# Visit counting and the set-up of the scatter loop on the Vector engine in product_edges

A Trainium2 kernel in raw Bass, reviewed for correctness before it was run.

## The reference

~~~python
import numpy as np
import jax
import jax.numpy as jnp
def _softmax(x, axis=-1):
    return jax.nn.softmax(x, axis=axis)
def _gelu(x):
    return jax.nn.gelu(x, approximate=True)
def _silu(x):
    return jax.nn.silu(x)
def _sigmoid(x):
    return jax.nn.sigmoid(x)
def _layernorm(x, axis=-1, eps=1e-05):
    m = jnp.mean(x, axis=axis, keepdims=True)
    v = jnp.var(x, axis=axis, keepdims=True)
    return (x - m) / jnp.sqrt(v + eps)
def _scatter_add(tgt, idx, src, axis=0):
    return tgt.at[idx].add(src)
def _segment_sum(src, seg, n):
    return jax.ops.segment_sum(src, seg, n)
kernel_name = 'mk_gnn_resnorm_d2_gnn_r8_2baa54'
def setup_inputs(seed: int=0):
    np.random.seed(seed)
    _w = jnp.asarray
    def _rec_inputs():
        import jax
        import jax.numpy as jnp
        _gk = jax.random.key(seed)
        x = -0.0003713 + 1 * jax.random.normal(jax.random.fold_in(_gk, 1), (12500, 128), jnp.float32)
        _s = jax.random.randint(jax.random.fold_in(_gk, 2), (200000,), 0, 12500, jnp.int32)
        _d = jax.random.randint(jax.random.fold_in(_gk, 3), (200000,), 0, 12500, jnp.int32)
        _loop = jnp.arange(12500, dtype=jnp.int32)
        src = jnp.concatenate([_s, _d, _loop])
        dst = jnp.concatenate([_d, _s, _loop])
        _o = jnp.argsort(dst, stable=True)
        src = src[_o]
        dst = dst[_o]
        edge_attr_4 = 0.00109026 + 0.999989 * jax.random.normal(jax.random.fold_in(_gk, 12), (412500, 4), jnp.float32)
        edge_attr_64 = 0.000103221 + 1.00003 * jax.random.normal(jax.random.fold_in(_gk, 13), (412500, 64), jnp.float32)
        node_vec1 = jax.random.uniform(jax.random.fold_in(_gk, 15), (12500, 1), jnp.float32, 0.0, 1)
        return (x, src, dst, edge_attr_4, edge_attr_64, node_vec1)
    x, src, dst, edge_attr_4, edge_attr_64, node_vec1 = _rec_inputs()
    def _L0_gnn_setup():
        import jax, jax.numpy as jnp
        import numpy as np
        N = 12500
        E = 200000
        D_IN = 128
        D_H = 128
        PROP_STEP = 2
        def _degree_norms(src, dst):
            ones = jnp.ones((src.shape[0],), dtype=jnp.float32)
            deg_out = jax.ops.segment_sum(ones, src, num_segments=N)
            deg_in = jax.ops.segment_sum(ones, dst, num_segments=N)
            dout = jnp.maximum(deg_out, 1.0) ** (-0.5)
            din = jnp.maximum(deg_in, 1.0) ** (-0.5)
            return (dout, din)
        def _gcn_conv(x, src, dst, dout, din, W, b):
            m = (x * dout[:, None])[src]
            agg = jax.ops.segment_sum(m, dst, num_segments=N)
            return agg * din[:, None] @ W + b
        key = jax.random.key(seed)
        k = jax.random.split(key, 6)
        in_feat = jax.random.normal(k[0], (N, D_IN), dtype=jnp.float32)
        edge_index = jax.random.randint(k[1], (2, E), 0, N, dtype=jnp.int64)
        s1 = 1.0 / np.sqrt(D_IN)
        s2 = 1.0 / np.sqrt(D_H)
        W1 = jax.random.normal(k[2], (D_IN, D_H), dtype=jnp.float32) * s1
        b1 = jnp.zeros((D_H,), dtype=jnp.float32)
        W2 = jax.random.normal(k[3], (D_H, D_H), dtype=jnp.float32) * s2
        b2 = jnp.zeros((D_H,), dtype=jnp.float32)
        return {'in_feat': in_feat, 'edge_index': edge_index, 'W1': W1, 'b1': b1, 'W2': W2, 'b2': b2}
    _L0_gnn_all = _L0_gnn_setup()
    _L0_gnn_in = {k: v for k, v in _L0_gnn_all.items() if k in ('W1', 'b1', 'W2', 'b2')}
    del _L0_gnn_all
    def _L1_gnn_setup():
        import jax, jax.numpy as jnp
        import numpy as np
        MUL = 32
        N_NODES = 6250
        N_EDGES = 100000
        NUM_NEIGHBORS = 16.0
        SQRT3 = 3.0 ** 0.5
        SILU_NORM = 1.679
        def split_irreps(x):
            x0 = x[..., :MUL]
            x1 = x[..., MUL:].reshape(x.shape[:-1] + (MUL, 3))
            return (x0, x1)
        def merge_irreps(x0, x1):
            return jnp.concatenate([x0, x1.reshape(x1.shape[:-2] + (MUL * 3,))], axis=-1)
        def fctp_scalar(x0, x1, a, W0, W1, fan_in):
            s = a / jnp.sqrt(jnp.asarray(fan_in, x0.dtype))
            o0 = x0 @ W0 * s
            o1 = jnp.einsum('nud,uw->nwd', x1, W1) * s[..., None]
            return (o0, o1)
        key = jax.random.key(seed)
        ks = jax.random.split(key, 17)
        inp = dict(node_input=jax.random.normal(ks[0], (N_NODES, 4 * MUL), jnp.float32), node_attr=jnp.ones((N_NODES, 1), jnp.float32), edge_src=jax.random.randint(ks[1], (N_EDGES,), 0, N_NODES), edge_dst=jax.random.randint(ks[2], (N_EDGES,), 0, N_NODES), edge_attr=jax.random.normal(ks[3], (N_EDGES, 4), jnp.float32), edge_scalars=jax.random.normal(ks[4], (N_EDGES, 64), jnp.float32))
        p = lambda k, sh: jax.random.normal(k, sh, jnp.float32)
        inp.update(W_sc0=p(ks[5], (MUL, MUL)), W_sc1=p(ks[6], (MUL, MUL)), W_l1_0=p(ks[7], (MUL, MUL)), W_l1_1=p(ks[8], (MUL, MUL)), W_fc1=p(ks[9], (64, 64)), W_fc2=p(ks[10], (64, 4 * MUL)), W_l2_A0=p(ks[11], (MUL, MUL)), W_l2_B0=p(ks[12], (MUL, MUL)), W_l2_C1=p(ks[13], (MUL, MUL)), W_l2_D1=p(ks[14], (MUL, MUL)), W_l3_A=p(ks[15], (MUL, 1)), W_l3_B=p(ks[16], (MUL, 1)))
        return inp
    _L1_gnn_all = _L1_gnn_setup()
    _L1_gnn_in = {k: v for k, v in _L1_gnn_all.items() if k in ('W_sc0', 'W_sc1', 'W_l1_0', 'W_l1_1', 'W_fc1', 'W_fc2', 'W_l2_A0', 'W_l2_B0', 'W_l2_C1', 'W_l2_D1', 'W_l3_A', 'W_l3_B')}
    del _L1_gnn_all
    return {'x': x, 'src': src, 'dst': dst, 'edge_attr_4': edge_attr_4, 'edge_attr_64': edge_attr_64, 'node_vec1': node_vec1, 'L0_gnn_W1': _L0_gnn_in['W1'], 'L0_gnn_b1': _L0_gnn_in['b1'], 'L0_gnn_W2': _L0_gnn_in['W2'], 'L0_gnn_b2': _L0_gnn_in['b2'], 'L1_gnn_W_sc0': _L1_gnn_in['W_sc0'], 'L1_gnn_W_sc1': _L1_gnn_in['W_sc1'], 'L1_gnn_W_l1_0': _L1_gnn_in['W_l1_0'], 'L1_gnn_W_l1_1': _L1_gnn_in['W_l1_1'], 'L1_gnn_W_fc1': _L1_gnn_in['W_fc1'], 'L1_gnn_W_fc2': _L1_gnn_in['W_fc2'], 'L1_gnn_W_l2_A0': _L1_gnn_in['W_l2_A0'], 'L1_gnn_W_l2_B0': _L1_gnn_in['W_l2_B0'], 'L1_gnn_W_l2_C1': _L1_gnn_in['W_l2_C1'], 'L1_gnn_W_l2_D1': _L1_gnn_in['W_l2_D1'], 'L1_gnn_W_l3_A': _L1_gnn_in['W_l3_A'], 'L1_gnn_W_l3_B': _L1_gnn_in['W_l3_B']}
def reference(x, src, dst, edge_attr_4, edge_attr_64, node_vec1, L0_gnn_W1, L0_gnn_b1, L0_gnn_W2, L0_gnn_b2, L1_gnn_W_sc0, L1_gnn_W_sc1, L1_gnn_W_l1_0, L1_gnn_W_l1_1, L1_gnn_W_fc1, L1_gnn_W_fc2, L1_gnn_W_l2_A0, L1_gnn_W_l2_B0, L1_gnn_W_l2_C1, L1_gnn_W_l2_D1, L1_gnn_W_l3_A, L1_gnn_W_l3_B):
    import jax
    import jax.numpy as jnp
    def _L0_gnn_ref(in_feat, edge_index, W1, b1, W2, b2):
        import jax, jax.numpy as jnp
        import numpy as np
        N = 12500
        E = 200000
        D_IN = 128
        D_H = 128
        PROP_STEP = 2
        def _degree_norms(src, dst):
            ones = jnp.ones((src.shape[0],), dtype=jnp.float32)
            deg_out = jax.ops.segment_sum(ones, src, num_segments=N)
            deg_in = jax.ops.segment_sum(ones, dst, num_segments=N)
            dout = jnp.maximum(deg_out, 1.0) ** (-0.5)
            din = jnp.maximum(deg_in, 1.0) ** (-0.5)
            return (dout, din)
        def _gcn_conv(x, src, dst, dout, din, W, b):
            m = (x * dout[:, None])[src]
            agg = jax.ops.segment_sum(m, dst, num_segments=N)
            return agg * din[:, None] @ W + b
        src, dst = (edge_index[0], edge_index[1])
        dout, din = _degree_norms(src, dst)
        h = _gcn_conv(in_feat, src, dst, dout, din, W1, b1)
        for _ in range(1, PROP_STEP):
            h = _gcn_conv(h, src, dst, dout, din, W2, b2)
        return h
    def _L1_gnn_ref(node_input, node_attr, edge_src, edge_dst, edge_attr, edge_scalars, W_sc0, W_sc1, W_l1_0, W_l1_1, W_fc1, W_fc2, W_l2_A0, W_l2_B0, W_l2_C1, W_l2_D1, W_l3_A, W_l3_B):
        import jax, jax.numpy as jnp
        import numpy as np
        MUL = 32
        N_NODES = 6250
        N_EDGES = 100000
        NUM_NEIGHBORS = 16.0
        SQRT3 = 3.0 ** 0.5
        SILU_NORM = 1.679
        def split_irreps(x):
            x0 = x[..., :MUL]
            x1 = x[..., MUL:].reshape(x.shape[:-1] + (MUL, 3))
            return (x0, x1)
        def merge_irreps(x0, x1):
            return jnp.concatenate([x0, x1.reshape(x1.shape[:-2] + (MUL * 3,))], axis=-1)
        def fctp_scalar(x0, x1, a, W0, W1, fan_in):
            s = a / jnp.sqrt(jnp.asarray(fan_in, x0.dtype))
            o0 = x0 @ W0 * s
            o1 = jnp.einsum('nud,uw->nwd', x1, W1) * s[..., None]
            return (o0, o1)
        n = node_input.shape[0]
        x0, x1 = split_irreps(node_input)
        h = SILU_NORM * jax.nn.silu(edge_scalars @ (W_fc1 / 8.0))
        weight = h @ (W_fc2 / 8.0)
        sc0, sc1 = fctp_scalar(x0, x1, node_attr, W_sc0, W_sc1, MUL)
        f0, f1 = fctp_scalar(x0, x1, node_attr, W_l1_0, W_l1_1, MUL)
        g0 = f0[edge_src]
        g1 = f1[edge_src]
        e0 = edge_attr[:, :1]
        e1 = edge_attr[:, 1:]
        wA, wC, wD, wB = (weight[:, :MUL], weight[:, MUL:2 * MUL], weight[:, 2 * MUL:3 * MUL], weight[:, 3 * MUL:])
        outA = wA * g0 * e0
        outB = wB * jnp.einsum('euk,ek->eu', g1, e1) / SQRT3
        outC = (wC * g0)[..., None] * e1[:, None, :]
        outD = wD[..., None] * g1 * e0[..., None]
        seg = lambda v: jax.ops.segment_sum(v, edge_dst, num_segments=n)
        inv = 1.0 / jnp.sqrt(jnp.asarray(NUM_NEIGHBORS, node_input.dtype))
        mA, mB, mC, mD = (seg(outA) * inv, seg(outB) * inv, seg(outC) * inv, seg(outD) * inv)
        s = node_attr / 8.0
        c0 = (mA @ W_l2_A0 + mB @ W_l2_B0) * s
        c1 = (jnp.einsum('nud,uw->nwd', mC, W_l2_C1) + jnp.einsum('nud,uw->nwd', mD, W_l2_D1)) * s[..., None]
        angle = 0.1 * (mA @ W_l3_A + mB @ W_l3_B) * s
        cos, sin = (jnp.cos(angle), jnp.sin(angle))
        return cos * merge_irreps(sc0, sc1) + sin * merge_irreps(c0, c1)
    edge_index = jnp.stack([src, dst])
    x = _layernorm(x + _L0_gnn_ref(x, edge_index, L0_gnn_W1, L0_gnn_b1, L0_gnn_W2, L0_gnn_b2), axis=-1)
    x = _layernorm(x + _L1_gnn_ref(x, node_vec1, src, dst, edge_attr_4, edge_attr_64, L1_gnn_W_sc0, L1_gnn_W_sc1, L1_gnn_W_l1_0, L1_gnn_W_l1_1, L1_gnn_W_fc1, L1_gnn_W_fc2, L1_gnn_W_l2_A0, L1_gnn_W_l2_B0, L1_gnn_W_l2_C1, L1_gnn_W_l2_D1, L1_gnn_W_l3_A, L1_gnn_W_l3_B), axis=-1)
    return x
_drawn_inputs = setup_inputs
def setup_inputs(seed=0):
    import zlib
    import numpy as np
    out = dict(_drawn_inputs(seed))
    spreads = {'L0_gnn_b1': (0.0, 0.1), 'L0_gnn_b2': (0.0, 0.1)}
    factors = {'edge_attr_4': 2.798,
     'edge_attr_64': 2.788,
     'L1_gnn_W_l1_0': 3.378,
     'L1_gnn_W_l1_1': 3.021,
     'L1_gnn_W_fc1': 2.822,
     'L1_gnn_W_fc2': 2.771,
     'L1_gnn_W_l2_A0': 7.547,
     'L1_gnn_W_l2_B0': 8.0,
     'L1_gnn_W_l2_C1': 4.421,
     'L1_gnn_W_l2_D1': 4.667,
     'L1_gnn_W_l3_A': 4.381,
     'L1_gnn_W_l3_B': 2.967,
     'L1_gnn_W_sc0': 5.346,
     'L1_gnn_W_sc1': 3.109}
    for name, (base, spread) in spreads.items():
        noise = np.random.default_rng([zlib.crc32(name.encode()), seed]).standard_normal(out[name].shape)
        drawn = base * np.exp(spread * noise) if base else spread * noise
        out[name] = jnp.asarray(drawn.astype(out[name].dtype))
    for name, factor in factors.items():
        out[name] = (out[name] * factor).astype(out[name].dtype)
    return out
~~~

## The kernel before

This version passed the check below.

Parts that the change does not touch are left out, as marked.

~~~python
from contextlib import ExitStack
import numpy as np
import concourse.bass as bass
from concourse import mybir
from concourse.alu_op_type import AluOpType as ALU
ACT = mybir.ActivationFunctionType
AX = mybir.AxisListType
F32 = mybir.dt.float32
BF16 = mybir.dt.bfloat16
I32 = mybir.dt.int32
I16 = mybir.dt.int16
F16 = mybir.dt.float16
P = 128
N = 12500
E = 412500
D = 128
MUL = 32
ES = 64
NB = -(-N // P)
TAIL = N - (NB - 1) * P
T = 8
GE = P * T
NG = -(-E // GE)
SLOTS = 8
FAR = 1 << 14
WIDE = 64
HID = T // 2 * P
PACK = HID + T * 4 + 2 * T
TC = -(-NG // P)
QB = 4
NQ = (NB - 1) // QB
PEELED = 8
AHEAD = 4
assert PEELED % AHEAD == 0 and NQ % AHEAD == 0
EPS = 1e-5
HI = NB
WIN = 5
WCOLS = WIN * HI
NW = N // WIN
WG = -(-NW // P)
BLK = 250
NBLK = N // BLK
BWIN = BLK // WIN
ROW = 32
MARKS = 4
STAGED = 2 * P // ROW
RT = -(-(NG * GE) // (P * P)) * P
ROWS = RT * MARKS
assert NBLK * BLK == N and BWIN * WIN == BLK and BWIN % 2 == 0 and WCOLS <= 512
BATCH = 4
RING = 2 * BATCH * 2
PAIRS = 3
LAG = 2
HALF = HI // 2
PART = 10
SPAN = 2 * BLK
NSPAN = N // SPAN
HCH = 7
NHC = HI // HCH
XSLOTS = 4
ASLOTS = 6
assert NBLK % PART == 0 and PART % 2 == 0 and NHC * HCH == HI and HALF * 2 == HI and NW % BATCH == 0
K_MSG = 1.679 / 8.0 / 4.0 / 8.0
K_DOT = K_MSG / 3.0 ** 0.5
K_F = 1.0 / 32.0 ** 0.5
PI = float(np.pi)
SINE_END = 3.1415925
ROUND = 1.5 * 2.0 ** 23
TAU_A = 6.28125
TAU_B = float(np.float32(np.floor((2 * np.pi - TAU_A) * 2.0 ** 21) / 2.0 ** 21))
TAU_C = float(np.float32(2 * np.pi - TAU_A - TAU_B))
# ... lines 72 to 112 left out
def worked_out(engine, reg, value):
    if isinstance(value, int):
        return value
    engine.reg_mov(reg, value)
    return reg
class Bounds:
# ... lines 119 to 129 left out
class Constants:
    def __init__(self, nc, ctx, c, w):
        self.c, self.w, self.n_loads = c, w, 0
        def sb(name, shape, dt=F32):
            return ctx.enter_context(nc.sbuf_tensor(name, shape, dt))
        def sem(name):
            c.past_semaphores.append(ctx.enter_context(nc.semaphore(name)))
# ... lines 137 to 227 left out
class BoundsTable:
    def __init__(self, nc, ctx, c, dst_groups, bounds_dram, base_dram):
        self.nc = nc
        self.c, self.dst_groups, self.bounds_dram, self.base_dram = c, dst_groups, bounds_dram, base_dram
        def sb(name, shape, dt=F32):
            return ctx.enter_context(nc.sbuf_tensor(name, shape, dt))
        def sem(name):
            c.past_semaphores.append(ctx.enter_context(nc.semaphore(name)))
# ... lines 236 to 271 left out
def find_windows(nc, c, w, edge_rows, marks, dst_groups, node_vec, bounds_dram, base_dram, degree_dram, lo_pair, key_t):
    ctx = ExitStack()
    with ctx:
        def sem(n):
            c.past_semaphores.append(ctx.enter_context(nc.semaphore("w_" + n)))
# ... lines 277 to 280 left out
        def sb(n, shape, dt=F32):
            return ctx.enter_context(nc.sbuf_tensor("w_" + n, shape, dt))
        WP = WG * P
        MC = RT // P
        EW = STAGED * ROW
# ... lines 286 to 306 left out
        lo = sb("lo", [P, 2, EW])
        rel = sb("rel", [P, 2, EW], BF16)
        rel_hi = sb("rel_hi", [P, 2, EW])
        key = sb("key", [P, 2, EW])
# ... lines 311 to 318 left out
        vec_turned = ctx.enter_context(nc.psum_tensor("w_vec_turned", [P, 512], F32))
        quads = ctx.enter_context(nc.psum_tensor("w_quads", [P, 512], F32))
        all_edges = ctx.enter_context(nc.psum_tensor("w_all", [P, 512], F32))
        turned = [ctx.enter_context(nc.psum_tensor(f"w_turned{i}", [P, 2, 2, P], F32)) for i in range(2)]
# ... lines 323 to 328 left out
        LINKS = 4
        with nc.Block() as block:
# ... lines 331 to 367 left out
            def _(dve):
# ... lines 369 to 406 left out
                def split_group(j):
# ... lines 408 to 416 left out
                    dve.tensor_scalar(by_row(lo_i), src, P - 1, None, ALU.bitwise_and).then_inc(chain, 1)
                    dve.tensor_scalar(by_row(rel), dst, own[:, j:j + 1], None, ALU.subtract)
                    dve.tensor_scalar(by_row(rel_hi), dst, own[:, j:j + 1], float(HI), ALU.subtract, ALU.mult
                                      ).then_inc(taken, 1)
# ... lines 421 to 423 left out
                    dve.tensor_tensor(key[:, b], rel_hi[:, b], hi_i[:, b], ALU.add).then_inc(split, 1)
                    dve.tensor_tensor(hit[:, b], rel[:, b, None, :].to_broadcast([P, WIN, EW]), column[:], ALU.is_equal
                                      ).then_inc(chain, 1)
                    dve.wait_ge(chain, n + 3)
# ... lines 428 to 471 left out
def count_edges(nc, c, lo_pair, key_t, a_dram):
    ctx = ExitStack()
    with ctx:
        def sb(n, shape, dt=F32):
            return ctx.enter_context(nc.sbuf_tensor("a_" + n, shape, dt))
        def sem(n):
            c.past_semaphores.append(ctx.enter_context(nc.semaphore("a_" + n)))
# ... lines 479 to 486 left out
        sums = ctx.enter_context(nc.psum_tensor("a_sums", [P, 2 * PAIRS, 512], F32))
        over_d = ctx.enter_context(nc.psum_tensor("a_over_d", [P, 2, 512], F32))
# ... lines 489 to 570 left out
def norm_degrees(nc, c, edges, degree_dram):
    ctx = ExitStack()
    with ctx:
        def sb(n, shape, dt=F32):
            return ctx.enter_context(nc.sbuf_tensor("s_" + n, shape, dt))
        def sem(n):
            return ctx.enter_context(nc.semaphore("s_" + n))
# ... lines 578 to 589 left out
        counts = ctx.enter_context(nc.psum_tensor("s_counts", [P, 2, 512], F32))
        turned = ctx.enter_context(nc.psum_tensor("s_turned", [P, 512], F32))
# ... lines 592 to 594 left out
        LINKS = 3
# ... lines 596 to 660 left out
def convolve_counts(nc, c, name, table, a_dram, acc, scaled=None):
    ctx = ExitStack()
    with ctx:
        def sb(n, shape, dt=F32):
            return ctx.enter_context(nc.sbuf_tensor(f"{name}_{n}", shape, dt))
        def sem(n):
            return ctx.enter_context(nc.semaphore(f"{name}_{n}"))
# ... lines 668 to 671 left out
        sums = [ctx.enter_context(nc.psum_tensor(f"{name}_sums{i}", [P, 2, BLK], F32)) for i in range(2)]
# ... lines 673 to 788 left out
def convolve_rest(nc, c, name, table, edges, acc):
    ctx = ExitStack()
    with ctx:
        def sb(n, shape, dt=F32):
            return ctx.enter_context(nc.sbuf_tensor(f"{name}_{n}", shape, dt))
        def sem(n):
            return ctx.enter_context(nc.semaphore(f"{name}_{n}"))
        ends = sb("ends", [P, 2 * T], I32)
        rows = sb("rows", [P, T, D])
        near = sb("near", [P, T])
        rel = sb("rel", [P, T])
        hot = sb("hot", [P, T, WIDE])
        flat = acc[:].rearrange("p b n -> p (b n)")
        sums = ctx.enter_context(nc.psum_tensor(f"{name}_sums", [P, 512], F32))
        ends_landed, rows_landed, rel_ready, hot_ready, sums_ready, sums_added, group_past = [
            sem(n) for n in ("ends_landed", "rows_landed", "rel_ready", "hot_ready", "sums_ready", "sums_added",
                             "group_past")]
        def groups(engine, label):
# ... lines 807 to 809 left out
        with nc.Block() as block:
# ... lines 811 to 828 left out
            def _(dve):
                dve.sem_inc(group_past, 1)
                visits = dve.alloc_register(f"{name}_dve_visits")
                rels = dve.alloc_register(f"{name}_dve_rels")
                first, past = [dve.alloc_register(f"{name}_dve_{n}") for n in ("first", "past")]
                dve.reg_mov(visits, 0)
                dve.reg_mov(rels, 0)
                with groups(dve, "dve") as g:
                    dve.wait_ge(ends_landed, dve.snap(g * 16 + 16))
                    dve.tensor_scalar(rel[:], ends[:, T:2 * T], c.base[:, bass.ds(g, 1)], c.ok_far[:, 0:1],
                                      ALU.subtract, ALU.add).then_inc(rel_ready, 1)
                    dve.reg_add(rels, rels, 1)
                    dve.load([first, past], c.bounds[0:1, bass.ds(g * 2, 2)])
                    with dve.Fori(first, past, WIDE) as node:
                        at = dve.snap(node, min_val=0, max_val=N - 1)
                        dve.wait_ge(rel_ready, rels)
                        dve.tensor_tensor(hot[:], c.iota[:, None, 0:WIDE].to_broadcast([P, T, WIDE]),
                                          rel[:, :, None].to_broadcast([P, T, WIDE]), ALU.is_equal).then_inc(hot_ready, 1)
                        dve.reg_add(visits, visits, 1)
                        dve.wait_ge(hot_ready, visits)
                        dve.tensor_scalar(rel[:], rel[:], float(-WIDE), None, ALU.add).then_inc(rel_ready, 1)
                        dve.reg_add(rels, rels, 1)
                        dve.wait_ge(sums_ready, visits)
                        dve.tensor_tensor(flat[:, bass.ds(at, WIDE)], flat[:, bass.ds(at, WIDE)], sums[:, 0:WIDE], ALU.add
                                          ).then_inc(sums_added, 1)
                        dve.wait_ge(sums_added, visits)
                    dve.sem_inc(group_past, 1)
            @block.tensor
            def _(pe):
                visits = pe.alloc_register(f"{name}_pe_visits")
                first, past = [pe.alloc_register(f"{name}_pe_{n}") for n in ("first", "past")]
                pe.reg_mov(visits, 1)
                with groups(pe, "pe") as g:
                    rows_due = pe.snap(g * (16 * T) + 16 * T)
                    pe.load([first, past], c.bounds[0:1, bass.ds(g * 2, 2)])
                    with pe.Fori(first, past, WIDE):
                        pe.wait_ge(rows_landed, rows_due)
                        pe.wait_ge(hot_ready, visits)
                        for t in range(T):
                            mm = pe.matmul(sums[:, 0:WIDE], rows[:, t, :], hot[:, t, :], start=t == 0, stop=t == T - 1)
                        mm.then_inc(sums_ready, 1)
                        pe.reg_add(visits, visits, 1)
def first_nodes(nc, c, acc, table):
    ctx = ExitStack()
    with ctx:
        agg = ctx.enter_context(nc.sbuf_tensor("n1_agg", [P, 2, QB, P], F32))
        bias = ctx.enter_context(nc.sbuf_tensor("n1_bias", [P, 2, QB, D], F32))
        out = ctx.enter_context(nc.sbuf_tensor("n1_out", [P, 2, QB, D], F32))
        prod = [ctx.enter_context(nc.psum_tensor(f"n1_prod{b}", [P, QB, D], F32)) for b in range(2)]
        agg_ready, prod_ready, bias_ready, made = [
            ctx.enter_context(nc.semaphore("n1_" + n)) for n in ("agg_ready", "prod_ready", "bias_ready", "made")]
        stored = [ctx.enter_context(nc.semaphore(f"n1_stored{i}")) for i in range(2)]
# ... lines 881 to 934 left out
class Norm:
    def __init__(self, nc, ctx, name):
        sb = lambda n, shape: ctx.enter_context(nc.sbuf_tensor(name + n, shape, F32))
# ... lines 938 to 988 left out
def second_nodes(nc, c, x, acc, x1_dram, table, skip_dram):
    ctx = ExitStack()
    with ctx:
        def sb(n, shape):
            return ctx.enter_context(nc.sbuf_tensor("n2_" + n, shape, F32))
        def sem(n):
            return ctx.enter_context(nc.semaphore("n2_" + n))
# ... lines 996 to 1003 left out
        prod = [ctx.enter_context(nc.psum_tensor(f"n2_prod{b}", [P, QB, D], F32)) for b in range(2)]
        turned = ctx.enter_context(nc.psum_tensor("n2_turned", [P, QB, P], F32))
        both = [ctx.enter_context(nc.psum_tensor(f"n2_both{b}", [P, QB, 2 * D], F32)) for b in range(2)]
# ... lines 1007 to 1127 left out
def product_edges(nc, c, table, packed, acc):
    ctx = ExitStack()
    with ctx:
        def sb(n, shape, dt=F32):
            return ctx.enter_context(nc.sbuf_tensor("t_" + n, shape, dt))
        def ps(n, shape=(P, 512)):
            return ctx.enter_context(nc.psum_tensor("t_" + n, list(shape), F32))
        def sem(n):
            return ctx.enter_context(nc.semaphore("t_" + n))
        group = sb("group", [P, SLOTS, PACK])
        rows = sb("rows", [P, SLOTS, T, D])
        hidden = sb("hidden", [P, HID])
        ad = sb("ad", [P, 2, T, 2 * MUL])
        cg = sb("cg", [P, T, MUL])
        ge = sb("ge", [P, T, 3, MUL])
        dot = sb("dot", [P, T, MUL])
        msg_ad = sb("msg_ad", [P, 2, T, D])
        msg_bc = sb("msg_bc", [P, 2, T, D])
        rel = sb("rel", [P, T])
        hot = sb("hot", [P, T, WIDE])
        sums = ps("sums", (P, 4, P))
        layer1 = [ps(f"layer1{i}") for i in range(2)]
        weight = [ps(f"weight{i}", (P, T, 4 * MUL)) for i in range(2)]
        loaded = [sem(f"loaded{i}") for i in range(SLOTS)]
        rows_landed = [sem(f"rows_landed{i}") for i in range(SLOTS)]
        layer1_ready, hidden_ready, weight_ready, ad_ready, ge_ready, cg_ready, dot_ready, msg_ready = [
            sem(n) for n in ("layer1_ready", "hidden_ready", "weight_ready", "ad_ready", "ge_ready", "cg_ready",
                             "dot_ready", "msg_ready")]
        rel_set, rel_ready, hot_ready, sums_ready, sums_added = [
            sem(n) for n in ("rel_set", "rel_ready", "hot_ready", "sums_ready", "sums_added")]
        flat = acc[:].rearrange("p h b n -> p h (b n)")
        def ends_of(slot):
            return group[:, slot, HID + 4 * T:PACK].bitcast(I32)
        def attrs_of(slot):
            return group[:, slot, HID:HID + 4 * T].rearrange("p (t k) -> p t k", k=4)
        def in_range(g):
            return not isinstance(g, int) or g < NG
        with nc.Block() as block:
            @block.sync
            def _(sp):
                past = sp.alloc_register("t_sp_past")
                sp.reg_mov(past, 0)
                def body(g, slot, r):
                    if later(g, SLOTS):
                        sp.reg_add(past, past, 1)
                        sp.wait_ge(msg_ready, past)
                    sp.dma_start(group[:, slot, :], packed[bass.ds(g, 1)].rearrange("a p e -> p (a e)")
                                 ).then_inc(loaded[slot], 16)
                split_groups(sp, body)
            @block.gpsimd
            def _(pool):
                landed, past = pool.alloc_register("t_pool_landed"), pool.alloc_register("t_pool_past")
                pool.reg_mov(landed, 0)
                pool.reg_mov(past, 0)
                def body(g, slot, r):
                    if slot == 0:
                        pool.reg_add(landed, landed, 16)
                    if later(g, SLOTS):
                        pool.reg_add(past, past, 1)
                    pool.wait_ge(loaded[0], 16)
                    pool.wait_ge(loaded[slot], landed)
                    if later(g, SLOTS):
                        pool.wait_ge(msg_ready, past)
                    for t in range(T):
                        pool.indirect_dma_start(
                            out=rows[:, slot, t, :], out_offset=None, in_=table,
                            in_offset=bass.IndirectOffsetOnAxis(ap=ends_of(slot)[:, t:t + 1], axis=0),
                        ).then_inc(rows_landed[slot], 16)
                split_groups(pool, body)
            @block.scalar
            def _(act):
                now = act.alloc_register("t_act_now")
                act.reg_mov(now, 1)
                def hide(slot):
                    act.wait_ge(layer1_ready, now)
                    act.activation(hidden[:], layer1[slot % 2][:], ACT.Silu, scale=0.125).then_inc(hidden_ready, 1)
                def scale_ad(slot):
                    act.wait_ge(weight_ready, now)
                    for t in range(T):
                        mul = act.activation(ad[:, slot % 2, t], weight[slot % 2][:, t, 0:2 * MUL], ACT.Copy,
                                             scale=attrs_of(slot)[:, t, 0:1])
                    mul.then_inc(ad_ready, 1)
                hide(0)
                scale_ad(0)
                act.reg_add(now, now, 1)
                hide(1)
                def body(g, slot, r):
                    if in_range(g + 1):
                        scale_ad((slot + 1) % SLOTS)
                    if in_range(g + 2):
                        act.reg_add(now, now, 1)
                        hide(slot)
                split_groups(act, body)
            @block.tensor
            def _(pe):
                now, landed, visits = [pe.alloc_register(f"t_pe_{n}") for n in ("now", "landed", "visits")]
                bounds = Bounds(pe, "t_pe_bound", c)
                bounds.load(0, 0)
                pe.reg_mov(now, 1)
                pe.reg_mov(landed, 16)
                pe.reg_mov(visits, 1)
                def layer_1(slot):
                    pe.wait_ge(loaded[slot], landed)
                    pe.matmul(layer1[slot % 2][:], c.w_fc1[:], group[:, slot, 0:HID], start=True, stop=True
                              ).then_inc(layer1_ready, 1)
                def layer_2(b):
                    pe.wait_ge(hidden_ready, now)
                    for j in range(T // 2):
                        mm = pe.matmul(weight[b][:, 2 * j:2 * j + 2, :], hidden[:, j * P:(j + 1) * P],
                                       c.w_fc2[:], start=True, stop=True)
                    mm.then_inc(weight_ready, 1)
                layer_1(0)
                layer_1(1)
                layer_2(0)
                def body(g, slot, r):
                    first, past = bounds.of(slot)
                    if in_range(g + 1):
                        pe.reg_add(now, now, 1)
                        layer_2((slot + 1) % 2)
                    bounds.load_next(g, slot)
                    if in_range(g + 2):
                        if (slot + 2) % SLOTS == 0:
                            pe.reg_add(landed, landed, 16)
                        layer_1((slot + 2) % SLOTS)
                    with pe.Fori(first, past, WIDE):
                        pe.reg_add(visits, visits, 1)
                        pe.wait_ge(hot_ready, visits)
                        for h, msg in enumerate((msg_ad, msg_bc)):
                            for t in range(T):
                                mm = pe.matmul(sums[:, 0, h * WIDE:(h + 1) * WIDE], msg[:, slot % 2, t, :],
                                               hot[:, t, :], start=t == 0, stop=t == T - 1)
                        mm.then_inc(sums_ready, 1)
                split_groups(pe, body)
            @block.vector
            def _(dve):
                dve.memset(acc[:, 0], 0.0)
                dve.memset(acc[:, 1], 0.0)
                dve.memset(sums[:], 0.0).then_inc(sums_ready, 1)
                dve.memset(hot[:], 0.0).then_inc(hot_ready, 1)
                now, landed, visits, before = [dve.alloc_register(f"t_dve_{n}")
                                               for n in ("now", "landed", "visits", "before")]
                bounds = Bounds(dve, "t_dve_bound", c)
                bounds.load(0, 0)
                for reg in (now, landed, before):
                    dve.reg_mov(reg, 0)
                dve.reg_mov(visits, 1)
                def add_sums():
                    at = dve.snap(before, min_val=0, max_val=N - 1)
                    both = sums[:, 0, :].rearrange("p (h n) -> p h n", h=2)
                    dve.wait_ge(sums_ready, visits)
                    dve.wait_ge(hot_ready, visits)
                    dve.tensor_tensor(flat[:, :, bass.ds(at, WIDE)], flat[:, :, bass.ds(at, WIDE)], both, ALU.add
                                      ).then_inc(sums_added, 1)
                def messages(g, slot):
                    b = slot % 2
                    w = weight[b]
                    e1 = attrs_of(slot)[:, :, 1:4]
                    g0 = rows[:, slot, :, 0:MUL]
                    g1 = rows[:, slot, :, MUL:D].rearrange("p t (k u) -> p t k u", k=3)
                    wide = [P, T, 3, MUL]
                    if slot == 0:
                        dve.reg_add(landed, landed, 16 * T)
                    dve.reg_add(now, now, 1)
                    dve.wait_ge(rows_landed[slot], landed)
                    dve.tensor_tensor(ge[:], g1, e1[:, :, :, None].to_broadcast(wide), ALU.mult).then_inc(ge_ready, 1)
                    dve.wait_ge(hot_ready, visits)
                    dve.tensor_scalar(rel[:], ends_of(slot)[:, T:2 * T], c.base[:, bass.ds(g, 1)], float(WIDE),
                                      ALU.subtract, ALU.add).then_inc(rel_set, 1)
                    dve.wait_ge(ad_ready, now)
                    dve.tensor_tensor(cg[:], w[:, :, 2 * MUL:3 * MUL], g0, ALU.mult).then_inc(cg_ready, 1)
                    dve.tensor_tensor(msg_ad[:, b, :, MUL:D].rearrange("p t (k u) -> p t k u", k=3),
                                      ad[:, b, :, None, MUL:2 * MUL].to_broadcast(wide), g1, ALU.mult)
                    dve.tensor_tensor(msg_ad[:, b, :, 0:MUL], ad[:, b, :, 0:MUL], g0, ALU.mult)
                    dve.wait_ge(ge_ready, now)
                    dve.tensor_reduce(dot[:], ge[:].rearrange("p t k u -> p t u k"), AX.X, ALU.add
                                      ).then_inc(dot_ready, 1)
                    dve.wait_ge(cg_ready, now)
                    dve.tensor_tensor(msg_bc[:, b, :, MUL:D].rearrange("p t (k u) -> p t k u", k=3),
                                      cg[:, :, None, :].to_broadcast(wide),
                                      e1[:, :, :, None].to_broadcast(wide), ALU.mult)
                    dve.wait_ge(dot_ready, now)
                    dve.tensor_tensor(msg_bc[:, b, :, 0:MUL], w[:, :, 3 * MUL:4 * MUL], dot[:], ALU.mult
                                      ).then_inc(msg_ready, 1)
                def body(g, slot, r):
                    first, past = bounds.of(slot)
                    messages(g, slot)
                    bounds.load_next(g, slot)
                    with dve.Fori(first, past, WIDE) as node:
                        add_sums()
                        dve.wait_ge(rel_set, now)
                        dve.tensor_scalar(rel[:], rel[:], float(-WIDE), None, ALU.add).then_inc(rel_ready, 1)
                        dve.wait_ge(sums_added, visits)
                        dve.reg_mov(before, node)
                        dve.wait_ge(rel_ready, visits)
                        dve.tensor_tensor(hot[:], c.iota[:, None, 0:WIDE].to_broadcast([P, T, WIDE]),
                                          rel[:, :, None].to_broadcast([P, T, WIDE]), ALU.is_equal
                                          ).then_inc(hot_ready, 1)
                        dve.reg_add(visits, visits, 1)
                split_groups(dve, body)
                add_sums()
def last_nodes(nc, c, acc, x1_dram, skip_dram, out_dram):
    ctx = ExitStack()
    with ctx:
        def sb(n, shape):
            return ctx.enter_context(nc.sbuf_tensor("n3_" + n, shape, F32))
        def sem(n):
            return ctx.enter_context(nc.semaphore("n3_" + n))
        W = D + 1
        agg = sb("agg", [P, 2, 2, QB, P])
        x1 = sb("x1", [P, AHEAD, QB, D])
        skip = sb("skip", [P, AHEAD, QB, D])
        turned_skip = sb("turned_skip", [P, QB, D])
        mix = sb("mix", [P, 2, QB, D])
        y = sb("y", [P, AHEAD, QB, D])
        out = sb("out", [P, 2, QB, D])
        raw, angle, turns, whole, r1, r2, r3, fold, cos_arg, sin_arg, cos, sin, sin_vec = [
            sb(n, [P, NB]) for n in ("raw", "angle", "turns", "whole", "r1", "r2", "r3", "fold", "cos_arg",
                                     "sin_arg", "cos", "sin", "sin_vec")]
        s = Norm(nc, ctx, "n3_")
        conv = [ctx.enter_context(nc.psum_tensor(f"n3_conv{b}", [P, 2, 512], F32)) for b in range(2)]
        agg_ready, conv_ready, conv_kept, angles, trig_ready, mix_ready, y_ready, out_ready, tail = [
            sem(n) for n in ("agg_ready", "conv_ready", "conv_kept", "angles", "trig_ready", "mix_ready",
                             "y_ready", "out_ready", "tail")]
        skip_turned = sem("skip_turned")
        s.semaphores(sem)
        landed = [sem(f"landed{i}") for i in range(AHEAD)]
        stored = [sem(f"stored{i}") for i in range(2)]
        with nc.Block() as block:
            @block.sync
            def _(sp):
                def load(i, slot, blocks):
                    if later(i, AHEAD):
                        sp.wait_ge(mix_ready, i - (AHEAD - 1))
                    for dst, src in ((x1, x1_dram), (skip, skip_dram)):
                        for p, sl, rows in rows_of(src, i, blocks):
                            sp.dma_start(dst[p, slot, sl], rows).then_inc(tail if blocks[-1] < P else landed[slot], 16)
                def store(i, slot, blocks):
                    b = slot % 2
                    sp.wait_ge(out_ready, i + 1)
                    for p, sl, rows in rows_of(out_dram, i, blocks):
                        sp.dma_start(rows, out[p, b, sl]).then_inc(stored[b], 16)
                staged_steps(sp, [load, None, None, None, None, store], AHEAD)
                for b in range(2):
                    sp.wait_ge(stored[b], 16 * stores_of(b))
            @block.scalar
            def _(act):
                def stage_sums(i, b, blocks):
                    k = len(blocks)
                    if later(i, 2):
                        act.wait_ge(conv_ready, i - 1)
                    act.activation(agg[:, b, 0, 0:k], acc[:, 0, bass.ds(i * QB, k), :], ACT.Copy)
                    act.activation(agg[:, b, 1, 0:k], acc[:, 1, bass.ds(i * QB, k), :], ACT.Copy
                                   ).then_inc(agg_ready, 1)
                node_steps(act, stage_sums)
                act.wait_ge(angles, 9)
                act.activation(cos[:], cos_arg[:], ACT.Sin).then_inc(trig_ready, 1)
                act.activation(sin[:], sin_arg[:], ACT.Sin).then_inc(trig_ready, 1)
                act.wait_ge(s.set_up, 1)
                def normalise(i, slot, blocks):
                    b = slot % 2
                    if later(i, 2):
                        act.wait_ge(stored[b], (i - b) * 8)
                    s.apply_scaled(act, y[:, slot], out[:, b], i, b, blocks).then_inc(out_ready, 1)
                staged_steps(act, [lambda i, slot, blocks: s.take_root(act, i, slot % 2, blocks), normalise], AHEAD)
            @block.gpsimd
            def _(pool):
                pool.wait_ge(trig_ready, 2)
                def mixed(i, slot, blocks):
                    b = slot % 2
                    if blocks[-1] < P:
                        pool.wait_ge(tail, 32 * len(blocks))
                        parts = [(slice(0, n), slice(j, j + 1)) for j, n in enumerate(blocks)]
                    else:
                        pool.wait_ge(landed[slot], (i - slot) * (32 // AHEAD) + 32)
                        parts = [(slice(0, P), slice(0, QB))]
                    if later(i, 1):
                        pool.wait_ge(mix_ready, i)
                    for p, sl in parts:
                        rows, k = p.stop, sl.stop - sl.start
                        last = pool.tensor_tensor(
                            turned_skip[p, sl], skip[p, slot, sl],
                            cos[p, bass.ds(i * QB + sl.start, k), None].to_broadcast([rows, k, D]), ALU.mult)
                    last.then_inc(skip_turned, 1)
                    pool.wait_ge(skip_turned, i + 1)
                    if later(i, 2):
                        pool.wait_ge(y_ready, i - 1)
                    for p, sl in parts:
                        last = pool.tensor_tensor(mix[p, b, sl], turned_skip[p, sl], x1[p, slot, sl], ALU.add)
                    last.then_inc(mix_ready, 1)
                staged_steps(pool, [mixed], AHEAD)
            @block.tensor
            def _(pe):
                def body(i, b, blocks):
                    pe.wait_ge(agg_ready, i + 1)
                    if later(i, 2):
                        pe.wait_ge(conv_kept, i - 1)
                    for j, n in enumerate(blocks):
                        to = conv[b][0:n, j // 2, (j % 2) * W:(j % 2 + 1) * W]
                        pe.matmul(to, agg[:, b, 0, j, 0:n], c.w_ad[:], start=True, stop=False)
                        mm = pe.matmul(to, agg[:, b, 1, j, 0:n], c.w_bc[:], start=False, stop=True)
                    mm.then_inc(conv_ready, 1)
                node_steps(pe, body)
            @block.vector
            def _(dve):
                dve.memset(raw[:], 0.0)
                s.clear(dve)
                def keep(i, b, blocks):
                    dve.wait_ge(conv_ready, i + 1)
                    pairs = [(j, 2, P) for j in range(0, QB, 2)] if blocks[-1] == P else [
                        (j, 1, n) for j, n in enumerate(blocks)]
                    for j, k, n in pairs:
                        both = conv[b][0:n, j // 2, (j % 2) * W:(j % 2 + k) * W].rearrange("p (k w) -> p k w", k=k)
                        dve.tensor_copy(acc[0:n, 0, bass.ds(i * QB + j, k), :], both[:, :, 0:D])
                        last = dve.tensor_copy(raw[0:n, bass.ds(i * QB + j, k)], both[:, :, D])
                    last.then_inc(conv_kept, 1)
                node_steps(dve, keep)
                dve.wait_ge(conv_kept, NQ + 1)
                def link(n, ins):
                    ins.then_inc(angles, 1)
                    dve.wait_ge(angles, n)
                link(1, dve.tensor_tensor(angle[:], raw[:], c.node_vec[:], ALU.mult))
                link(2, dve.tensor_scalar(turns[:], angle[:], 1.0 / (2 * PI), ROUND, ALU.mult, ALU.add))
                link(3, dve.tensor_scalar(whole[:], turns[:], -ROUND, None, ALU.add))
                link(4, dve.scalar_tensor_tensor(r1[:], whole[:], -TAU_A, angle[:], ALU.mult, ALU.add))
                link(5, dve.scalar_tensor_tensor(r2[:], whole[:], -TAU_B, r1[:], ALU.mult, ALU.add))
                link(6, dve.scalar_tensor_tensor(r3[:], whole[:], -TAU_C, r2[:], ALU.mult, ALU.add))
                link(7, dve.scalar_tensor_tensor(fold[:], r3[:], -1.0, r3[:], ALU.mult, ALU.max))
                link(8, dve.tensor_scalar(cos_arg[:], fold[:], -1.0, PI / 2, ALU.mult, ALU.add))
                link(9, dve.tensor_scalar(sin_arg[:], r3[:], SINE_END, -SINE_END, ALU.min, ALU.max))
                dve.wait_ge(trig_ready, 2)
                link(10, dve.tensor_tensor(sin_vec[:], sin[:], c.node_vec[:], ALU.mult))
                def residual(i, slot, blocks):
                    b = slot % 2
# ... lines 1461 to 1476 left out
def gnn_kernel(nc, x, edges, edge_rows, marks, dst_groups, packed, node_vec, w, out):
    def dram(name, shape, dt=F32):
        return nc.dram_tensor(name, shape, dt, kind="Internal").ap()
# ... lines 1480 to 1489 left out
    with ctx:
        def sb(name, shape, dt=F32):
            return ctx.enter_context(nc.sbuf_tensor(name, shape, dt))
        c = Kept()
        c.past_semaphores = []
        c.near_landed = ctx.enter_context(nc.semaphore("near_landed"))
        c.staged_landed = [ctx.enter_context(nc.semaphore(f"staged_landed{j}")) for j in range(4)]
# ... lines 1497 to 1511 left out
        with nc.sbuf_tensor("lo_pair", [P, WG * P, 2, 2], BF16) as lo_pair, \
                nc.sbuf_tensor("key_t", [P, 2, WG * P], F32) as key_t:
# ... lines 1514 to 1517 left out
        with nc.sbuf_tensor("acc_0", [D, NB + 1, P], F32) as acc:
# ... lines 1519 to 1524 left out
        with nc.sbuf_tensor("acc", [D, 2, NB + 1, P], F32) as acc:
            product_edges(nc, c, table_2, packed, acc)
            last_nodes(nc, c, acc, x1_dram, skip_dram, out)
WEIGHTS = ["L0_gnn_W1", "L0_gnn_b1", "L0_gnn_W2", "L0_gnn_b2", "L1_gnn_W_sc0", "L1_gnn_W_sc1", "L1_gnn_W_l1_0",
           "L1_gnn_W_l1_1", "L1_gnn_W_fc1", "L1_gnn_W_fc2", "L1_gnn_W_l2_A0", "L1_gnn_W_l2_B0", "L1_gnn_W_l2_C1",
           "L1_gnn_W_l2_D1", "L1_gnn_W_l3_A", "L1_gnn_W_l3_B"]
def kernel(**inputs):
# ... lines 1532 to 1557 left out
    def given(name, a):
        a = np.ascontiguousarray(a)
        arrays[f"in_{name}"] = a
        return nc.dram_tensor(f"in_{name}", a.shape, mybir.dt.from_np(a.dtype), kind="ExternalInput").ap()
# ... lines 1562 to 1569 left out
    out = nc.dram_tensor("out_0", [N, D], F32, kind="ExternalOutput").ap()
# ... lines 1571 to 1574 left out
~~~

## The change

The edge-product stage scatters messages to nodes in windows of 64, and the Vector engine counts window visits against several semaphores. This change starts `rel_ready` at one through an initial clear of `rel`, so that it begins at the same value as `sums_ready` and `hot_ready`. `visits` then advances as soon as the previous sums are added, and the window start is recorded in `before` after the new one-hot has been issued. The arithmetic and the Tensor engine's side stay as they were.

~~~diff
--- before.py
+++ after.py
@@ -1263,8 +1263,9 @@
                 dve.memset(acc[:, 0], 0.0)
                 dve.memset(acc[:, 1], 0.0)
                 dve.memset(sums[:], 0.0).then_inc(sums_ready, 1)
                 dve.memset(hot[:], 0.0).then_inc(hot_ready, 1)
+                dve.memset(rel[:], 0.0).then_inc(rel_ready, 1)
                 now, landed, visits, before = [dve.alloc_register(f"t_dve_{n}")
                                                for n in ("now", "landed", "visits", "before")]
                 bounds = Bounds(dve, "t_dve_bound", c)
                 bounds.load(0, 0)
@@ -1316,14 +1317,14 @@
                         add_sums()
                         dve.wait_ge(rel_set, now)
                         dve.tensor_scalar(rel[:], rel[:], float(-WIDE), None, ALU.add).then_inc(rel_ready, 1)
                         dve.wait_ge(sums_added, visits)
-                        dve.reg_mov(before, node)
+                        dve.reg_add(visits, visits, 1)
                         dve.wait_ge(rel_ready, visits)
                         dve.tensor_tensor(hot[:], c.iota[:, None, 0:WIDE].to_broadcast([P, T, WIDE]),
                                           rel[:, :, None].to_broadcast([P, T, WIDE]), ALU.is_equal
                                           ).then_inc(hot_ready, 1)
-                        dve.reg_add(visits, visits, 1)
+                        dve.reg_mov(before, node)
                 split_groups(dve, body)
                 add_sums()
 def last_nodes(nc, c, acc, x1_dram, skip_dram, out_dram):
     ctx = ExitStack()
~~~

## The check

The check is the build for the chip, then a run in the instruction-level simulator with its race detector on. The run must end, and the outputs must be finite and agree with the reference within bounds. The ways it can end:

A. it passes
B. a data race: two accesses to the same memory (SBUF, PSUM or DRAM) that nothing orders, a PSUM bank conflict among them
C. a semaphore race: a wait that different increments can meet, or an increment or clear that is not ordered with a wait and can change what the wait sees
D. deadlock or hang: instructions wait on each other for ever, whether the build finds the cycle, the simulator stops, or the run times out
E. NaN or inf turns up in an output or on the way
F. wrong values: finite, but they differ from the reference by more than the check allows
G. a read of memory that was never written or still holds another tile's data, or an access out of bounds
H. the build refuses the kernel: no space, an operand or instruction that the hardware rules do not allow, or a check of the builder such as low-precision accumulation
I. the chip stops the program with an error

## The review, before the run

**Counts in the window loop.** Let `visits` = v on entry; it starts at 1.
- The memsets leave `sums_ready` = 1, `hot_ready` = 1 and now `rel_ready` = 1.
- `add_sums()` waits for `sums_ready` >= v and `hot_ready` >= v, then raises `sums_added` to v.
- The in-place `rel` update raises `rel_ready` to v+1. The wait on `sums_added` still uses v, because `reg_add` follows it.
- After `reg_add`, `wait_ge(rel_ready, visits)` asks for v+1, which is exactly that update. On trip one this is 2: one from the memset and one from the update. Without the memset it would hang; without the earlier `reg_add` the wait would be one short.
- `hot` then raises `hot_ready` to v+1.
- The PE loop adds one first, waits for `hot_ready` >= v+1, and raises `sums_ready` to v+1.

The counts close on every trip and in the final `add_sums()`. After the loop, `messages` waits for `hot_ready` >= v+1, as before. No deadlock or short wait.

**`before`.** `add_sums` snaps it at the top of the next trip, and `reg_mov(before, node)` is still inside the same trip. It now comes even later after the `sums_added` wait. The node offset is unchanged, so the values are unchanged.

**`hot` and `sums`.** PE reads of `hot` end before `sums_ready`, which DVE waits for before rewriting `hot`. DVE's read of `sums` ends before `sums_added`, which is waited for before the next `hot` frees PE. Safe.

**`rel` inside the loop.** The update is ordered after its source by `wait_ge(rel_set, now)`, and after the previous `hot` read by `wait_ge(hot_ready, visits)`. `hot` reads it after `rel_ready`. Safe.

**`rel` at the start, the least trusted place.** The change adds a new writer: `dve.memset(rel[:], 0.0).then_inc(rel_ready, 1)`. The next write to the same bytes is in `messages(0, 0)`: `dve.tensor_scalar(rel[:], ends_of(slot)[:, T:2 * T], ...)`. The DVE waits between them are these:
- `wait_ge(rows_landed[slot], landed)` depends on the gather DMAs, which depend on `loaded` and on nothing from DVE.
- `wait_ge(hot_ready, visits)` with `visits` = 1 is met by the `hot` memset. That memset stands before the `rel` memset, so its completion says nothing about the later one.

The first wait on `rel_ready` comes only in the loop, after the second write. `ge` is issued in between, but its `ge_ready` wait also comes after the `rel` write. So two writes to `rel` on one engine have no semaphore between them.

This kernel does not treat program order as completion. `ge` to `dot` has a `ge_ready` wait although four instructions stand between them. `convolve_rest` waits on `hot_ready` before its in-place `rel` update, which guards only a same-engine write after read. The Pool in `last_nodes` waits on `mix_ready` before rewriting `turned_skip`, again for its own read. The Trainium skill's VectorE page says the drain between Vector instructions is not a visibility fence. Under that rule, memset followed by `tensor_scalar` is an unordered pair.

Counter-evidence: `last_nodes` clears `raw` by memset, and `keep` later writes it after a wait on `conv_ready` only. That passed. It shows same-engine write-write is tolerated unless `s.clear(dve)`, not shown, contains a wait. This is the real doubt.

**Semaphore ordering.** `rel_ready` has increments from DVE only. The second follows the `rel_set`, `ge_ready` and `cg_ready` waits, which cover the memset. No ambiguous wait.

**Values, shapes and numerics.** On silicon the short memset would be long finished, and the second write replaces all of `rel`, so a wrong value or NaN is unlikely. The memset is an ordinary [128, 8] fp32 write; no new allocation, bank or operand rule arises. No read becomes uninitialised.

A 41%, B 52%, C 2%, D 2%, E 0.5%, F 1%, G 0.5%, H 0.5%, I 0.5%

Forecast: B.

## The result

The version failed with a data race.

~~~text
RaceCondition: Single-core race (core 0)
WRITE(t_rel) without proper synchronization with prior op WRITE(t_rel) which is DVE instruction #6501, but this WRITE is only synchronized with DVE instructions through #6500.
Prior Instruction I-44204 : DVE Memset out=[dt.float32@t_rel_set:[[8, 128], [1, 8]]] mode=Const constant=0  update:S[t_rel_ready]++1
Current Instruction I-44215 : DVE TensorScalarPtr wait:S[t_hot_ready]>=R[DVE_t_dve_visits] out=[dt.float32@t_rel_set:[[8, 128], [1, 8]]] in=[dt.int32@t_group_set+552:[[4480, 128], [1, 8]], dt.float32@c_base_set:[[512, 128], [1, 1]], 64] op0=AluOpType.subtract reverse0=False op1=AluOpType.add reverse1=False apply_transpose=False is_tensor_scalar_addr=False is_scalar_tensor_tensor=False is_tensor_tensor_scan=False negate_second_output=False  update:S[t_rel_set]++1
~~~

## The repair

A later version passed the same check. Against the failing version:

~~~diff
--- before.py
+++ after.py
@@ -1257,20 +1257,20 @@
                                 mm = pe.matmul(sums[:, 0, h * WIDE:(h + 1) * WIDE], msg[:, slot % 2, t, :],
                                                hot[:, t, :], start=t == 0, stop=t == T - 1)
                         mm.then_inc(sums_ready, 1)
                 split_groups(pe, body)
             @block.vector
             def _(dve):
                 dve.memset(acc[:, 0], 0.0)
                 dve.memset(acc[:, 1], 0.0)
                 dve.memset(sums[:], 0.0).then_inc(sums_ready, 1)
+                dve.memset(rel[:], 0.0).then_inc(rel_ready, 1)
                 dve.memset(hot[:], 0.0).then_inc(hot_ready, 1)
-                dve.memset(rel[:], 0.0).then_inc(rel_ready, 1)
                 now, landed, visits, before = [dve.alloc_register(f"t_dve_{n}")
                                                for n in ("now", "landed", "visits", "before")]
                 bounds = Bounds(dve, "t_dve_bound", c)
                 bounds.load(0, 0)
                 for reg in (now, landed, before):
                     dve.reg_mov(reg, 0)
                 dve.reg_mov(visits, 1)
                 def add_sums():
                     at = dve.snap(before, min_val=0, max_val=N - 1)
~~~

## Why

**The fault.** The added `dve.memset(rel[:], 0.0).then_inc(rel_ready, 1)` stands after `dve.memset(hot[:], 0.0).then_inc(hot_ready, 1)`. The next write of `rel` is in `messages`: `dve.tensor_scalar(rel[:], ends_of(slot)[:, T:2 * T], c.base[:, bass.ds(g, 1)], ...)`. No wait between the two writes covers the added memset.

**Which write the tool caught.** `HID` is 512, so `ends_of(slot)[:, T:2 * T]` starts 512 + 32 + 8 = 552 elements into a slot. A row of `group` is 8 × 560 = 4480 elements. The message reads `t_group_set+552:[[4480, 128], [1, 8]]`, which is slot 0. The `c_base_set` operand has no offset, so it is column 0. This is the write for g = 0, where `visits` is 1.

**The order of events.** In code order on the Vector engine:
- The `hot` memset brings `hot_ready` to 1.
- The `rel` memset brings `rel_ready` to 1.
- `messages` waits on `rows_landed`, which for this first group depends on no DVE instruction of the block, and issues the `ge` multiply.
- `dve.wait_ge(hot_ready, visits)` asks for 1, which the `hot` memset alone supplies.
- The `tensor_scalar` writes `rel`.

The tool gives the memset as DVE instruction #6501 and says the second write is "only synchronized with DVE instructions through #6500". It does not name #6500. In the code, the instruction just before the `rel` memset is the `hot` memset, and the wait printed on the failing instruction is `S[t_hot_ready]>=R[DVE_t_dve_visits]`. The wait therefore reaches one instruction too few. The first wait on `rel_ready` is inside the window loop, after this write.

The version before had no such pair. The `tensor_scalar` was the first write of `rel`, and `rel_ready` started at zero.

**The repair.** Its only change is to put the `rel` memset ahead of the `hot` memset. The same `hot_ready` wait now vouches for the `hot` memset and, by the "through #N" rule, for every earlier DVE instruction, the `rel` memset included. No wait and no count changes: `rel_ready` still starts at 1.

This cures the fault under the checker's rule, since the existing wait now covers the memset by its place in the queue. The two `acc` memsets are covered in the same way. They carry no increment and stand before Vector instructions whose increments `messages` and `add_sums` wait for, the `hot` memset among them.

**Lines not at fault.** The earlier `dve.reg_add(visits, visits, 1)` and the later `dve.reg_mov(before, node)` are untouched by the repair, and the repaired version passes. With `rel_ready` starting at 1, the wait for v + 1 is met by the update of the same trip.

The memset has no use as data, because `messages` overwrites all of `rel` before anything reads it. It only offsets the count. The version before shows that the loop also passes without the memset and with the old register order.

**Not settled.** The evidence does not show why `raw` in `last_nodes`, cleared by memset and later written by `keep`, passes, because `s.clear(dve)` is left out. A wait on `rel_ready` straight after the misplaced memset should also order the pair (not run).

## On a chip

Harm on a chip looks unlikely: the `ge` multiply and the `rows_landed` wait stand between the two writes, and the `tensor_scalar` replaces every element of `rel`. The Trainium skill's VectorE page measures stale data for a same-engine read after a write with no semaphore, and reports that one intervening Vector instruction removes it; it gives no measurement of two writes, and no chip run is shown.

## The review in hindsight

The review named the right pair and chose the right letter. The deciding step was working out which increment satisfies the wait: "That memset stands before the `rel` memset, so its completion says nothing about the later one." The tool's "through #6500" says the same.

It still gave 41% to a pass, largely because of `raw` in `last_nodes`: "It shows same-engine write-write is tolerated unless `s.clear(dve)`, not shown, contains a wait." That precedent was open, since the lines that could decide it are left out. A clearer one stood beside the change. The two `acc` memsets carry no increment, yet `add_sums` updates `acc` after waiting on `sums_ready` and `hot_ready`, whose first increments come from memsets placed after them. `messages` also waits on later Vector increments before that update. Since that version passed, a wait on a later Vector compute instruction's increment covers the earlier ones, and the new memset fell outside the cover by one place.

## What to carry to other kernels

When an initial write is added only to offset a semaphore count, treat it as a write: find the next access to those bytes and the wait that orders the two. In this checker, as seen here on the Vector engine, a wait met by a compute instruction's increment covers that engine's compute instructions up to the one that incremented and nothing after it, so the place of an initialiser among its neighbours matters. DMAs are not shown to follow this, and the Trainium skill's DMA page says they do not complete in issue order. The checker can refuse two writes on one engine, as it did here, so they need the same look as a write and a read. Check the first trip with real numbers, because there the wait may be met by the set-up code itself.
